# A change to a kernel

A Trainium2 kernel in raw Bass. Each change is traced through the code before it is run; then its result is given, and at the end why.

## The inputs

From the reference program:

~~~python
kernel_name = 'mk_early_fusion_d2_tok_img1024_r4_3d11f0'
~~~

The reference program's inputs, by name, type and shape:

~~~text
x: float32 [16, 3, 128, 128]
txt: float32 [16, 77, 256]
L0_tok_Wp: float32 [256, 768]
L0_tok_b: float32 [256]
L0_attn_Wq: float32 [256, 512]
L0_attn_Wkv: float32 [256, 1024]
L0_attn_Wo: float32 [512, 256]
L0_ffn_w_gate: float32 [256, 8]
L0_ffn_w_gate_up: float32 [8, 256, 2048]
L0_ffn_w_down: float32 [8, 1024, 256]
L1_attn_wq: float32 [256, 256]
L1_attn_wk: float32 [256, 256]
L1_attn_wv: float32 [256, 256]
L1_attn_wo_w: float32 [256, 256]
L1_attn_wo_b: float32 [256]
L1_ffn_attn_mask: bool [1024, 1024]
L1_ffn_Wg: float32 [256, 16]
L1_ffn_Wq: float32 [16, 256, 64]
L1_ffn_bq: float32 [16, 64]
L1_ffn_Wkv: float32 [16, 256, 128]
L1_ffn_bkv: float32 [16, 128]
L1_ffn_Wo: float32 [16, 64, 256]
L1_ffn_bo: float32 [256]
L1_ffn_ln_g: float32 [256]
L1_ffn_ln_b: float32 [256]
~~~

## The kernel

This version passes the check below. Parts that the changes do not touch are left out, as marked.

~~~python
import concourse.bass as bass
from concourse import mybir
from contextlib import ExitStack
IMAGES = 16
PATCHES = 64
TEXT = 77
SEQ = PATCHES + TEXT
D = 256
P = 128
KC = D // P
TILES = -(-IMAGES * SEQ // P)
ROWS = TILES * P
REST = SEQ - P
# ... lines 14 to 18 left out
HG = P // DH1
RQ = HG * REST
# ... lines 21 to 23 left out
EXPERTS = 8
# ... lines 25 to 30 left out
HF, DHF = 16, 64
POS = ROWS // IMAGES
GB = P // IMAGES
PAIRS = HF // 2
GROUPS = 3
GT = TILES // GROUPS
HT = GT // 2
EXPW = KC * 2 * F + FK * D
# ... lines 39 to 44 left out
class Count:
# ... lines 46 to 50 left out
    def enter(self, i, per):
        self.mark, self.per, self.off = self.n, per, i * per
    def leave(self, turns):
        assert self.n - self.mark == self.per, (self.n - self.mark, self.per)
        self.n, self.off = self.mark + self.per * turns, 0
def ds(start, size):
    return bass.ds(start, size)
# ... lines 58 to 60 left out
def fusion_kernel(nc, patches, txt, pos_table, row_vectors, w_tok, w_qkv0, w_o0, w_gate, w_gu, w_down,
                  w_qkv1, w_o1, rope, w_router, w_qkvf, b_qkvf, w_of, constants, out):
    f32, i32 = mybir.dt.float32, mybir.dt.int32
    ALU, ACT, X = mybir.AluOpType, mybir.ActivationFunctionType, mybir.AxisListType.X
    ctx = ExitStack()
    with ctx:
# ... lines 67 to 80 left out
        ao1_d = dram("attn1_scratch", [ROWS, D])
        x3_d = dram("x3_scratch", [ROWS, D])
        h3_d = dram("h3_scratch", [ROWS, D])
        aof_d = dram("aof_scratch", [POS * HF, D])
        psum = ctx.enter_context(nc.psum_tensor("psum", [P, 8, 512], f32))
        const = sb("const", [P, C_WIDTH])
        ident = const[:, C_IDENT:C_IDENT + P]
        tri = const[:, C_TRI:C_TRI + P]
        blockones = const[:, C_BLOCK:C_BLOCK + P]
# ... lines 90 to 97 left out
        rowv = sb("rowv", [P, 5, D])
        ones = sb("ones", [P, P])
        zeros = sb("zeros", [P, D])
        minus16 = sb("minus16", [P, 1])
        eps = sb("eps", [P, 1])
# ... lines 103 to 108 left out
        wexp = sb("wexp", [P, 2 * EXPW])
# ... lines 110 to 123 left out
        def S(name):
            if name not in sems:
                sems[name] = ctx.enter_context(nc.semaphore(name))
            return sems[name]
        def view(base, at, *shape):
            n = 1
            for x in shape:
                n *= x
            v = base[:, at:at + n]
            if len(shape) == 1:
                return v
            names = "abcd"[:len(shape)]
            return v.rearrange(f"p ({' '.join(names)}) -> p {' '.join(names)}", **dict(zip(names, shape)))
# ... lines 137 to 216 left out
        vraw = view(wexp, 4512, 2, 2 * HG * V1)
# ... lines 218 to 227 left out
        FIRST_AT, LAST_AT = (0, UNIT + 4 * REST), (4 * P, UNIT)
# ... lines 229 to 237 left out
        xg = view(big, TILES * D, TILES, D)
        xgs = view(wexp, 8960, GT, D)
        stg = view(work, 0, GT, 6)
        mvg = view(work, 40, GT, 2)
        rg = view(work, 56, GT)
        lg3 = view(work, 512, TILES, HF)
# ... lines 244 to 246 left out
        m3 = view(work, 1952, 3 * GB)
        sel = view(work, 1980, TILES, HF)
        selb = view(work, 2268, 2, GB, HF)
        sel_all = view(work, 2524, TILES, P)
        hgT = view(big, 2 * TILES * D, KC, HF, POS)
        x3T = view(work, 4828, 2, KC, P)
        wf = view(wexp, 0, 2, KC, 3, 2 * DHF)
        wof = view(wexp, 1536, 2, D)
        bf = view(wexp, 2048, PAIRS, 3)
# ... lines 256 to 262 stand in the diff
        rf = view(wexp, 4048, 2)
        aofm = view(wexp, 4052, 2, 2, D)
        aofr = view(wexp, 5076, 2, 2, D)
# ... lines 266 to 272 stand in the diff
            return bass.AP(rows_d.tensor, 0, [[D, POS], [SEQ * D, IMAGES], [1, D]])
        ROWS_X2, ROWS_X1, ROWS_A1, ROWS_X3 = (TILES * n for n in range(4))
        PRODUCT_O1, PRODUCT_ROUTER = (TILES * n for n in range(1, 3))
        RESIDUAL_3 = GT
        ROOT_3, ROOT_4, ROOT_5 = GROUPS, GROUPS + TILES // 2, 2 * GROUPS + TILES // 2
# ... lines 278 to 283 stand in the diff
            "gmix_ready",
            "ys_slot_ready",
            "v1_ones",
# ... lines 287 to 295 left out
        def _(sp):
            sp.dma_start(wtok_sb, w_tok).then_inc(S("tables_ld"), 16)
            sp.dma_start(posb, pos_table).then_inc(S("tables_ld"), 16)
            sp.dma_start(rowv[:, :, :], row_vectors).then_inc(S("tables_ld"), 16)
            with sp.Fori(0, IMAGES // 4) as i:
                for s in range(2):
                    t = 2 * i + s
                    sp.wait_ge(S("tok_ps"), t + 1)
                    sp.dma_start(pt[:, s, :, :], patches[ds(t, 1), :, :, :].rearrange("o p k n -> p (o k) n")).then_inc(S(f"pt_ld{s}"), 16)
# ... lines 305 to 309 left out
            sp.dma_start(wo_sb[:, :, :], w_o0).then_inc(S("weights_ld"), 16)
            sp.dma_start(wgate_sb[:, :, :], w_gate).then_inc(S("weights_ld"), 16)
            sp.dma_start(wrout_sb[:, :, :], w_router).then_inc(S("weights_ld"), 16)
            sp.dma_start(aof_d[SEQ * HF:POS * HF, :], zeros[0:(POS - SEQ) * HF, :]).then_inc(S("zero_st"), 16)
            with sp.Fori(0, TILES // 2) as i:
                for s in range(2):
                    t = 2 * i + s
                    sp.wait_ge(S("v0_ready"), t + 2)
                    sp.dma_start(v0_d[ds(t * P, P), :], vst[:, s, :]).then_inc(S(f"v0_st{s}"), 16)
# ... lines 319 to 321 left out
            sp.dma_start(wqkv1_sb, w_qkv1).then_inc(S("weights_ld"), 16)
            sp.dma_start(wo1_sb, w_o1).then_inc(S("weights_ld"), 16)
            sp.wait_ge(S("qkT_ready"), 2 * TILES + 2)
            for b in range(IMAGES):
# ... lines 326 to 329 left out
                sp.dma_start(vrest[:, s, :], v0_d[b * SEQ + P:b * SEQ + P + KR, :].unsqueeze(0).to_broadcast([CH0, KR, INNER])).then_inc(S(f"v0_ld{s}"), 16)
            sp.wait_ge(S("dve_did"), DID["tables_ready"])
            for e in range(EXPERTS):
                end = sp.value_load(pad_tab[0:1, e:e + 1], min_val=e * REGION, max_val=e * REGION + ROWS)
                sp.dma_start(xs_d[ds(end, P), :], zeros[:, :]).then_inc(S("zero_st"), 16)
            for r in range(RING):
                sp.wait_ge(S(f"xs_st{r}"), 32 * len(range(r, TILES, RING)))
            sp.wait_ge(S("zero_st"), 16 * (EXPERTS + 1))
            for j in range(SLOT_TILES):
# ... lines 339 to 341 left out
                sp.dma_start(xsl[:, s, :], xs_d[ds(row, P), :]).then_inc(S(f"xsl_ld{s}"), 16)
            with sp.Fori(0, TILES // 2) as i:
                for s in range(2):
                    t = 2 * i + s
                    sp.wait_ge(S("qkr_ready"), t + 1)
# ... lines 347 to 353 stand in the diff
                    sp.wait_ge(S("pv1_ps"), b + 1)
                    sp.dma_start(v1m[:, s, :, :], v1_d[ds(b * SEQ, P), :].rearrange("p (h v) -> p h v", h=H1)).then_inc(S(f"v1_ld{s}"), 16)
                    sp.dma_start(vraw[0:RQ, s, :], v1_d[ds(b * SEQ + P, REST), :].unsqueeze(0).to_broadcast([HG, REST, H1 * V1])).then_inc(S(f"v1_ld{s}"), 16)
# ... lines 357 to 363 stand in the diff
                    sp.wait_ge(S("rowsT_ps"), ROWS_A1 + t + 1)
                    sp.dma_start(a1T_in[:, s, :], ao1_d[ds(t * P, P), :]).then_inc(S(f"aT_ld{s}"), 16)
            with sp.Fori(0, GROUPS) as g:
                sp.wait_ge(S("x3_ready"), g + 1)
                sp.dma_start(x3_d[ds(g * GT * P, GT * P), :].rearrange("(t p) d -> p t d", p=P), x3[:, ds(g * GT, GT), :]).then_inc(S("x3_st"), 16)
            sp.wait_ge(S("x3_st"), 16 * GROUPS)
            for r in range(2):
                sp.sem_inc(S(f"xg_ld{r}"), 16 * HT)
            def load_rows(rows, rows_d, t, loaded):
                for n in range(HT):
                    sp.dma_start(rows[:, ds(t + n, 1), :].rearrange("p o d -> p (o d)"), by_position(rows_d)[ds((t + n) * GB, GB), :, :]).then_inc(loaded, 16)
            with sp.Fori(0, GROUPS) as g:
                for r in range(2):
                    sp.wait_ge(S(f"xg_ld{r}"), 16 * HT * (g + 1))
                    sp.sem_inc(S("passed"), 1)
                    load_rows(xg, x3_d, g * GT + r * HT, S(f"xg_ld{r}"))
            sp.wait_ge(S("h3_st"), 16)
# ... lines 381 to 396 stand in the diff
            for r in range(2):
                sp.sem_inc(S(f"aofl_ld{r}"), 16)
            with sp.Fori(0, GROUPS) as g:
                for r in range(2):
# ... lines 401 to 412 stand in the diff
                    nc.gpsimd.indirect_dma_start(xs_d, bass.IndirectOffsetOnAxis(slot[:, t, k:k + 1], 0), xn2(t), None).then_inc(S(f"xs_st{t % RING}"), 16)
            for n, (at, w_) in enumerate(((0, w_gu[0, :, 0:2048]), (2048, w_gu[0, :, 2048:4096]), (4096, w_down[0, :, :]))):
                pool.wait_ge(S("v0_ps"), 2 * n + 1)
                nc.gpsimd.dma_start(wraw0[:, at:at + 2048], w_).then_inc(S("wexp_ld"), 16)
# ... lines 417 to 424 left out
            for e in range(1, EXPERTS):
                at = ((e + 1) % 2) * EXPW
# ... lines 427 to 431 left out
                nc.gpsimd.tensor_copy(f32r(whigh[:, at:at + EXPW]), wraw).then_inc(S("split"), 1)
                pool.wait_ge(S("split"), e + 3)
                nc.gpsimd.tensor_tensor(f32r(wlow[:, at:at + EXPW]), wraw, whigh[:, at:at + EXPW], ALU.subtract).then_inc(S("wexp_ready"), 1)
# ... lines 435 to 440 left out
            for t in range(TILES):
                if t >= RING:
                    pool.wait_ge(S("combined"), t - RING + 1)
# ... lines 444 to 450 stand in the diff
                    pool.wait_ge(S("qkT1_ready"), b + 5)
                    pool.wait_ge(S("sr_ps"), b + 1)
                    nc.gpsimd.tensor_copy(q1[:, s, :, :], qkT1[:, 0:2, ds(b * SEQ, P)])
                    for g in range(2):
                        nc.gpsimd.tensor_tensor(kblk[:, s, g, :, :], qkT1[:, 2 + g, ds(b * SEQ, SEQ)].unsqueeze(1).to_broadcast([P, HG, SEQ]),
                                                headmask.unsqueeze(2).to_broadcast([P, HG, SEQ]), ALU.mult)
                    for g in range(2):
                        m = nc.gpsimd.tensor_tensor(qblk[:, s, g, :].rearrange("p (h i) -> p h i", h=HG),
                                                    qkT1[:, g, ds(b * SEQ + P, REST)].unsqueeze(1).to_broadcast([P, HG, REST]),
                                                    headmask.unsqueeze(2).to_broadcast([P, HG, REST]), ALU.mult)
                    m.then_inc(S("q1_ready"), 1)
                    pool.wait_ge(S(f"v1_ld{s}"), 32 * (i + 1))
                    pool.wait_ge(S("pv1_ps"), b + 1)
# ... lines 464 to 470 stand in the diff
            pool.wait_ge(S("rowsT_ps"), ROWS_X3 + TILES + 2)
            with pool.Fori(0, GROUPS) as g:
                for n in range(GT):
                    t = g * GT + n
                    pool.wait_ge(S("hg_ps"), t + 1)
                    nc.gpsimd.tensor_copy(xgs[:, n, :], xg[:, t, :]).then_inc(S("xgs_ready"), 1)
            pool.wait_ge(S("hgT_ready"), 2 * TILES + 4)
            with pool.Fori(0, PAIRS // 2) as i:
                for s in range(2):
# ... lines 480 to 495 stand in the diff
            for s in range(2):
                act.sem_inc(S(f"tok_st{s}"), 32)
            with act.Fori(0, IMAGES // 4) as i:
                for s in range(2):
                    t = 2 * i + s
                    act.wait_ge(S("tok_ready"), t + 3)
                    for r in range(2):
                        act.dma_start(h0_img[ds(2 * t + r, 1), 0:PATCHES, :].rearrange("o n d -> (o n) d"),
# ... lines 504 to 511 left out
            def root0(g):
                act.wait_ge(S("ln_stats"), g + 1)
                nc.scalar.activation(rstd[:, g * GT:(g + 1) * GT], mv[:, g * GT:(g + 1) * GT, 1], ACT.Sqrt).then_inc(S("ln_root"), 1)
# ... lines 515 to 523 left out
            def qkv_step(t, s, i, first=False, last=False):
# ... lines 525 to 535 left out
                nc.scalar.activation(snorm[:, s, :], ssum[:, s, :], ACT.Sqrt).then_inc(S("snorm_ready"), 1)
# ... lines 537 to 544 left out
            with act.Fori(2, TILES // 2 - 1) as i:
                qkv_step(2 * i + 1, 1, i)
# ... lines 547 to 553 stand in the diff
                    act.wait_ge(S("v0_ps"), b - 1)
                act.wait_ge(S("s0_ps"), 2 * b + 1)
                nc.scalar.activation(view(pm[:, s, Q0:Q0 + S0], 0, 2, 3 * SEQ), psum[:, 2:4, 0:3 * SEQ], ACT.Exp,
                                     bias=minus16[:, :], scale=16.0).then_inc(S("p0_ready"), 1)
                act.wait_ge(S("s0_ps"), 2 * b + 2)
                nc.scalar.activation(view(pm[:, s, 0:Q0], 0, 2, 2 * SEQ), psum[:, 0:2, 0:2 * SEQ], ACT.Exp,
                                     bias=minus16[:, :], scale=16.0).then_inc(S("p0_ready"), 1)
# ... lines 561 to 565 left out
            def first_reciprocal(b):
# ... lines 567 to 570 left out
                nc.scalar.activation(r0[:, s, :, :], r0[:, s, :, :], ACT.Exp, scale=-1.0).then_inc(S("r0_ready"), 1)
            def root2(t):
                act.wait_ge(S("var2_ready"), t + 2)
                nc.scalar.activation(rstd[:, t:t + 2], mv[:, t:t + 2, 1], ACT.Ln, bias=eps[:, :]).then_inc(S("log_ready"), 1)
                act.wait_ge(S("log_ready"), logs.next())
                nc.scalar.activation(rstd[:, t:t + 2], rstd[:, t:t + 2], ACT.Exp, scale=-0.5).then_inc(S("root2_ready"), 2)
# ... lines 577 to 604 left out
            nc.scalar.activation(gmix, gmix, ACT.Exp).then_inc(S("act_did"), 1)
# ... lines 606 to 618 left out
            def keep_y(j, s, i):
# ... lines 620 to 623 left out
                act.dma_start(ys_d[ds(j * P, P), :], yst[:, s, :]).then_inc(S(f"ys_st{s}"), 16)
# ... lines 625 to 640 left out
            def root1(p_):
                act.wait_ge(S("ln_stats"), ROOT_3 + p_ + 1)
                nc.scalar.activation(rstd[:, 2 * p_:2 * p_ + 2], mv[:, 2 * p_:2 * p_ + 2, 1], ACT.Sqrt, bias=eps[:, :]).then_inc(S("ln_root"), 1)
            def norm1(t):
                act.wait_ge(S("scale_ready"), t // 2 + 1)
                if t >= 2:
                    act.wait_ge(S("rowsT_ps"), ROWS_X1 + t + 1)
                nc.scalar.activation(xn[:, t % 2, :], h[:, t, :], ACT.Identity, bias=mv[:, t, 0:1], scale=rstd[:, t:t + 1]).then_inc(S("xn1_ready"), 1)
            def keep_qkT1(t):
                act.wait_ge(S("qkT1_ps"), t + 3)
                nc.scalar.activation(qkT1[:, :, ds(t * P, P)], psum[:, 6, :].rearrange("p (k n) -> p k n", k=4), ACT.Copy).then_inc(S("qkT1_ready"), 1)
# ... lines 652 to 677 left out
            keep_qkT1(TILES - 1)
            for s in range(2):
# ... lines 680 to 686 stand in the diff
                nc.scalar.activation(w, w, ACT.Exp, scale=DH1 ** -0.5).then_inc(S("p1_ready"), 1)
            def keep_wT(b, s, n):
                act.wait_ge(S("wT_ps"), 5 * b + n + 1)
# ... lines 690 to 694 left out
            def exp_rest(b):
                act.wait_ge(S("mr_ready"), b + 1)
                for g in range(2):
                    m = nc.scalar.activation(wr[0:RQ, g, :], psum[0:RQ, 7, g * SEQ:(g + 1) * SEQ], ACT.Exp, bias=mr[0:RQ, g:g + 1],
                                             scale=DH1 ** -0.5, accum_out=rr[0:RQ, g:g + 1])
# ... lines 700 to 705 left out
            def store_main(b, s):
                act.wait_ge(S("a1_ready"), b + 1)
                act.dma_start(ao1_d[ds(b * SEQ, P), :], a1m[:, s, :, :].rearrange("p h v -> p (h v)")).then_inc(S(f"a1_st{s}"), 16)
            def store_rest(b, s):
                act.wait_ge(S("a1r_ready"), b + 2)
                for g in range(2):
                    act.dma_start(ao1_d[ds(b * SEQ + P, REST), g * P:(g + 1) * P].rearrange("q (h d) -> h q d", h=HG), a1r[0:RQ, s, g, :]).then_inc(S(f"a1r_st{s}"), 16)
# ... lines 713 to 741 left out
            def root4(g):
                act.wait_ge(S("ln_stats"), ROOT_4 + g + 1)
                nc.scalar.activation(rg, mvg[:, :, 1], ACT.Sqrt).then_inc(S("ln_root"), 1)
# ... lines 745 to 758 left out
            act.wait_ge(S("h3_ready"), GROUPS)
            act.dma_start(h3_d.rearrange("(t p) d -> p t d", p=P), h[:, :, :]).then_inc(S("h3_st"), 16)
            act.wait_ge(S("dve_did"), DID["lg3_ready"])
            nc.scalar.activation(lg3, lg3, ACT.Exp).then_inc(S("act_did"), 1)
            act.sem_inc(S("hgT_ready"), 4)
            with act.Fori(0, TILES // 2) as i:
                for s in range(2):
                    t = 2 * i + s
                    act.wait_ge(S("hg_ps"), t + 5)
                    for k in range(KC):
                        nc.scalar.activation(hgT[:, k, :, ds(t * GB, GB)].rearrange("p h b -> p b h"),
# ... lines 770 to 803 stand in the diff
            def step(ins):
                ins.then_inc(S("dve_step"), 1)
                dve.wait_ge(S("dve_step"), c.next())
            def root_tiles(lo, hi, n):
                for t in range(lo, hi):
                    m = nc.vector.bn_aggr(mv[:, t, :], st6[:, t, :])
                step(m)
                step(nc.vector.tensor_scalar(mv[:, lo:hi, 1], mv[:, lo:hi, 1], 1e-5, None, ALU.add))
                dve.sem_inc(S("ln_stats"), 1)
                dve.wait_ge(S("ln_root"), n)
                step(nc.vector.reciprocal(rstd[:, lo:hi], rstd[:, lo:hi]))
            def normed(out_, t):
                return nc.vector.tensor_scalar(out_, h[:, t, :], mv[:, t, 0:1], rstd[:, ds(t, 1)], ALU.subtract, ALU.mult)
            dve.wait_ge(S("tables_ld"), 48)
            step(nc.vector.tensor_tensor(posb, posb, rowv[:, 0, :], ALU.add))
# ... lines 819 to 841 left out
            def low_x0T(t, s):
                dve.wait_ge(S("xT_ready"), t + 3)
                nc.vector.tensor_tensor(f32r(x0Tl[:, s, :, :]), psum[:, 5, 0:D].rearrange("p (k n) -> p k n", k=KC), xTh[:, s, :, :],
                                        ALU.subtract).then_inc(S("xTl_ready"), 1)
            def qk_step(t, s, ahead=2):
# ... lines 847 to 852 left out
                nc.vector.tensor_reduce(ssum[:, s, :], sq.rearrange("p (g d) -> p g d", d=DH0), X, ALU.add).then_inc(S("ssum_ready"), 1)
# ... lines 854 to 857 left out
                nc.vector.tensor_tensor(qkn[:, s, :].rearrange("p (g d) -> p g d", d=DH0),
                                        psum[:, 2 * s:2 * s + 2, :].rearrange("p a (g d) -> p (a g) d", d=DH0),
                                        snorm[:, s, :].unsqueeze(2).to_broadcast([P, 16, DH0]), ALU.mult).then_inc(S("qkn_ready"), 1)
# ... lines 861 to 914 left out
            def choose(t, n=2):
                rows, shape = slice(t, t + n), [P, n, EXPERTS]
# ... lines 917 to 929 left out
            def give_slots(t, n=2):
                rows = slice(t, t + n)
# ... lines 932 to 1082 left out
            def scale1(p_):
                rows = slice(2 * p_, 2 * p_ + 2)
                dve.wait_ge(S("ln_root"), ROOT_3 + p_ + 1)
                step(nc.vector.reciprocal(rstd[:, rows], rstd[:, rows]))
                nc.vector.scalar_tensor_tensor(out=mv[:, rows, 0], in0=mv[:, rows, 0], scalar=-1.0, in1=rstd[:, rows],
                                               op0=ALU.mult, op1=ALU.mult).then_inc(S("scale_ready"), 1)
# ... lines 1089 to 1136 left out
            def divide_main(b, s, turn):
# ... lines 1138 to 1141 left out
                nc.vector.tensor_tensor(a1m[:, s, :, :], pv[:, :, 0:DH1], rs1.unsqueeze(2).to_broadcast([P, H1, DH1]), ALU.mult).then_inc(S("a1_ready"), 1)
            def divide_rest(b, s, turn):
# ... lines 1144 to 1149 left out
                nc.vector.tensor_tensor(a1r[0:RQ, s, :, :], a1r[0:RQ, s, :, :], rr[0:RQ, :].unsqueeze(2).to_broadcast([RQ, 2, DH1]), ALU.mult).then_inc(S("a1r_ready"), 1)
            def image1_dve(b, s, turn, first=False, last=False):
# ... lines 1152 to 1156 left out
                if not last:
# ... lines 1158 to 1163 left out
            with dve.Fori(0, IMAGES // 2 - 1) as i:
                c.enter(i, 18)
                image1_dve(2 * i + 1, 1, i)
                image1_dve(2 * i + 2, 0, i + 1)
# ... lines 1168 to 1174 stand in the diff
                    m = nc.vector.bn_aggr(mvg[:, n, :], stg[:, n, :])
                step(m)
                step(nc.vector.tensor_scalar(mvg[:, :, 1], mvg[:, :, 1], 1e-5, None, ALU.add))
                dve.sem_inc(S("ln_stats"), 1)
                dve.wait_ge(S("ln_root"), before + g + 1)
                step(nc.vector.reciprocal(rg, rg))
            with dve.Fori(0, GROUPS) as g:
                c.enter(g, 5)
# ... lines 1183 to 1188 left out
                for n in range(GT):
                    m = nc.vector.bn_stats(stg[:, n, :], h[:, g * GT + n, :])
# ... lines 1191 to 1197 left out
            with dve.Fori(0, GROUPS) as g:
                for n in range(GT):
                    t = g * GT + n
                    if n % HT == 0:
                        dve.wait_ge(S(f"xg_ld{n // HT}"), 16 * HT * (g + 2))
                    dve.wait_ge(S("rowsT_ps"), ROWS_X3 + t - 1)
                    nc.vector.tensor_copy(xgs[:, n, :], xg[:, t, :]).then_inc(S("xgs_ready"), 1)
# ... lines 1205 to 1234 left out
            step(nc.vector.tensor_copy(sel, psum[:, 6, 0:TILES * HF].rearrange("p (t h) -> p t h", h=HF)))
            dve.sem_inc(S("sel_all_ready"), 2)
            def select_tile(t, s):
                dve.wait_ge(S("hg_ps"), t + 3)
                nc.vector.tensor_tensor(selb[:, s, :, :], sel[:, t, :].unsqueeze(1).to_broadcast([P, GB, HF]),
                                        headmask.unsqueeze(2).to_broadcast([P, GB, HF]), ALU.mult).then_inc(S("selb_ready"), 1)
            def keep_selection(t, s):
                dve.wait_ge(S("hg_ps"), t + 5)
                nc.vector.tensor_copy(sel_all[:, t, :], psum[:, 2 + s, 0:P]).then_inc(S("sel_all_ready"), 1)
            select_tile(0, 0)
            with dve.Fori(0, TILES // 2 - 1) as i:
                for s in range(2):
                    select_tile(2 * i + s + 1, 1 - s)
                    keep_selection(2 * i + s, s)
# ... lines 1249 to 1315 stand in the diff
            pe.wait_ge(S("tables_ld"), 48)
            with pe.Fori(0, IMAGES // 4) as i:
                for s in range(2):
# ... lines 1319 to 1379 left out
            def weights_of(s, ch, r):
                at = r * 2 * SEQ + ch * SEQ if ch < 2 else Q0 + r * 3 * SEQ + (ch - 2) * SEQ
                return pm[:, s, at:at + SEQ]
            def rest_of(s, r, lo, n):
                at = Q0 + r * 3 * SEQ + 2 * SEQ
# ... lines 1385 to 1524 left out
            before, ready, at = first, expert_of(1), place_of(1)
# ... lines 1526 to 1577 left out
            def transpose1(b, s, n):
# ... lines 1579 to 1582 left out
                if n < 4:
                    for hd in range(4):
                        at = FIRST_AT[n % 2] + hd * P
# ... lines 1586 to 1663 left out
            pe.wait_ge(S("weights_ld"), 16 * 3)
# ... lines 1665 to 1688 left out
            for n, rows in enumerate((P, P, 32)):
                m = nc.tensor.transpose(psum[:, 6, n * P:n * P + rows], oT[0:rows, n * P:(n + 1) * P], ident[0:rows, 0:rows])
# ... lines 1691 to 1694 left out
            with pe.Fori(0, GROUPS) as g:
                for n in range(GT):
# ... lines 1697 to 1700 left out
                    pe.wait_ge(S("hgT_ready"), 2 * t + 2)
                    selm = selb[:, s, :, :].rearrange("p b h -> p (b h)")
# ... lines 1703 to 1710 stand in the diff
                    for r in range(2):
                        for k in range(KC):
# ... lines 1713 to 1746 stand in the diff
    c = np.zeros((P, C_WIDTH), np.float32)
    r = np.arange(P)
    c[:, C_IDENT:C_IDENT + P] = np.eye(P)
    c[:, C_TRI:C_TRI + P] = r[:, None] < r[None, :]
    c[:, C_BLOCK:C_BLOCK + P] = r[:, None] // DHF == r[None, :] // DHF
# ... lines 1752 to 1755 left out
    c[:, C_REST:C_REST + 8] = (r[:, None] // REST == np.arange(8))
# ... lines 1757 to 1771 left out
def layouts(i):
# ... lines 1773 to 1785 left out
    bf = np.stack([i["L1_ffn_bq"], i["L1_ffn_bkv"][:, :DHF], i["L1_ffn_bkv"][:, DHF:]], 1)
    bf = bf.reshape(PAIRS, 2, 3, DHF).transpose(1, 3, 0, 2).reshape(P, PAIRS * 3)
    rowv = np.stack([i["L0_tok_b"], i["L1_attn_wo_b"], i["L1_ffn_bo"], i["L1_ffn_ln_g"], i["L1_ffn_ln_b"]])
# ... lines 1789 to 1814 left out
~~~

## The check

Each version is built for the chip and then run in the instruction-level simulator with its race detector on. The run must end, and the outputs must be finite and agree with the reference within bounds. A version can fail by a data race, a semaphore race, a deadlock, NaN or inf, wrong values, a read of memory that it has not written, or a refusal by the build. The simulator fills memory that was never written with NaN and refuses most reads of bytes that still belong to an earlier tile.

## Change 1, to the kernel above

~~~diff
--- before.py
+++ after.py
@@ -256,7 +256,7 @@
         hgp = view(wexp, 2072, 2, KC, 2, SEQ)
         qf = view(wexp, 3200, SEQ)
         kf = view(wexp, 3341, SEQ)
-        vf = view(wexp, 3482, SEQ)
+        vf = view(wexp, 10500, 2, SEQ)
         ef = view(wexp, 3623, SEQ)
         af = view(wexp, 3764, 2, SEQ)
         mf = view(wexp, 4046, 2)
@@ -266,7 +266,6 @@
         o1 = view(big, 0, GT, D)
         aofl = view(big, 2 * TILES * D, TILES, D)
         h3b = view(big, 3 * TILES * D, TILES, D)
-        sel_s = view(wexp, 7636, 2, P)
         AHEAD = 2
         LASTB = SEQ - (TILES - 1) * GB
         def by_position(rows_d):
@@ -278,6 +277,7 @@
         YG_FROM = 32 * (TILES // RING)
         TOTALS, PROBS_T, CHOICES = 1, 2, 3
         W0_HIGH, EXP_GATES, EXP_HEADS = 1, 2, 3
+        FILLS, VRAW_ZERO, H_BIAS = 4, 5, 6
         DID = {name: n + 1 for n, name in enumerate((
             "w0low_ready",
             "tables_ready",
@@ -347,7 +347,7 @@
                     sp.dma_start(rp[:, s, :, :], rope[:, ds(t, 1), :, :].rearrange("p o k n -> p (o k) n")).then_inc(S(f"rp_ld{s}"), 16)
             for s in range(2):
                 sp.wait_ge(S(f"v1_st{s}"), 16 * (TILES // 2 + 1))
-            sp.wait_ge(S("vraw_zero"), 1)
+            sp.wait_ge(S("pool_did"), VRAW_ZERO)
             with sp.Fori(0, IMAGES // 2) as i:
                 for s in range(2):
                     b = 2 * i + s
@@ -357,7 +357,7 @@
             for s in range(2):
                 sp.wait_ge(S(f"a1_st{s}"), 16 * (IMAGES // 2 + 1))
                 sp.wait_ge(S(f"a1r_st{s}"), 32 * (IMAGES // 2 + 1))
-            sp.wait_ge(S("a1_pad"), 16)
+            sp.wait_ge(S("zero_st"), 16 * (EXPERTS + 2))
             with sp.Fori(0, TILES // 2) as i:
                 for s in range(2):
                     t = 2 * i + s
@@ -381,16 +381,18 @@
             with sp.Fori(0, GROUPS) as g:
                 for r in range(2):
                     load_rows(h3b, h3_d, g * GT + r * HT, S("h3b_ld"))
-            sp.dma_start(bf, b_qkvf.rearrange("p (a b) -> p a b", a=PAIRS)).then_inc(S("bf_ld"), 16)
-            def load_pair(i, s):
-                p_ = 2 * i + s
+            sp.dma_start(bf, b_qkvf.rearrange("p (a b) -> p a b", a=PAIRS)).then_inc(S("weights_ld"), 16)
+            def load_wf(p_):
                 sp.wait_ge(S("qkvf_ps"), p_ + 1)
-                sp.dma_start(wf[:, s, :, :, :].rearrange("p k x n -> p (k x n)"), w_qkvf[ds(p_, 1), :, :].rearrange("o p n -> p (o n)")).then_inc(S(f"wf_ld{s}"), 16)
+                sp.dma_start(wf[:, p_ % 2, :, :, :].rearrange("p k x n -> p (k x n)"), w_qkvf[p_, :, :]).then_inc(S(f"wf_ld{p_ % 2}"), 16)
+            def load_wof(p_):
                 sp.wait_ge(S("aof_ps"), 2 * p_ + 2)
-                sp.dma_start(wof[:, s, :], w_of[ds(p_, 1), :, :].rearrange("o p n -> p (o n)")).then_inc(S(f"wof_ld{s}"), 16)
-            with sp.Fori(0, PAIRS // 2) as i:
-                for s in range(2):
-                    load_pair(i, s)
+                sp.dma_start(wof[:, p_ % 2, :], w_of[p_, :, :]).then_inc(S(f"wof_ld{p_ % 2}"), 16)
+            load_wf(0)
+            for p_ in range(PAIRS):
+                if p_ + 1 < PAIRS:
+                    load_wf(p_ + 1)
+                load_wof(p_)
             for s in range(2):
                 sp.wait_ge(S(f"aof_st{s}"), 32 * (PAIRS // 2 + 1))
             sp.wait_ge(S("zero_st"), 16 * (EXPERTS + 1))
@@ -401,12 +403,20 @@
                     sp.wait_ge(S(f"aofl_ld{r}"), 16 * (g + 1))
                     sp.dma_start(aofl[:, ds(g * GT + r * HT, HT), :],
                                  aof_d[ds((g * GT + r * HT) * P, HT * P), :].rearrange("(n p) d -> p n d", p=P)).then_inc(S(f"aofl_ld{r}"), 16)
+            for t in range(TILES):
+                sp.wait_ge(S("out_ready"), t + 1)
+                if t < TILES - 1:
+                    sp.dma_start(out.rearrange("s b d -> b s d")[t * GB:(t + 1) * GB, :, :], o1[:, t % GT, :]).then_inc(S(f"out_st{t % GT}"), 16)
+                else:
+                    sp.dma_start(out.rearrange("s b d -> b s d")[SEQ - LASTB:SEQ, :, :], o1[0:LASTB * IMAGES, t % GT, :]).then_inc(S(f"out_st{t % GT}"), 16)
+            for n in range(GT):
+                sp.wait_ge(S(f"out_st{n}"), 16 * GROUPS)
         @block.gpsimd
         def _(pool):
-            nc.gpsimd.memset(zeros[:, :], 0.0).then_inc(S("fills"), 1)
-            nc.gpsimd.memset(ones[:, :], 1.0).then_inc(S("fills"), 1)
-            nc.gpsimd.memset(minus16[:, :], -16.0).then_inc(S("fills"), 1)
-            nc.gpsimd.memset(eps[:, :], 1e-5).then_inc(S("fills"), 1)
+            nc.gpsimd.memset(zeros[:, :], 0.0).then_inc(S("pool_did"), 1)
+            nc.gpsimd.memset(ones[:, :], 1.0).then_inc(S("pool_did"), 1)
+            nc.gpsimd.memset(minus16[:, :], -16.0).then_inc(S("pool_did"), 1)
+            nc.gpsimd.memset(eps[:, :], 1e-5).then_inc(S("pool_did"), 1)
             def scatter(t):
                 pool.wait_ge(S("slot_ready"), t + 1)
                 for k in range(2):
@@ -444,7 +454,7 @@
                 for k in range(2):
                     nc.gpsimd.indirect_dma_start(yg[:, k, t, :], None, ys_d, bass.IndirectOffsetOnAxis(ys_slot[:, t, k:k + 1], 0)).then_inc(S(f"xs_st{t % RING}"), 16)
             pool.wait_ge(S("qkT1_ready"), 5)
-            nc.gpsimd.memset(vraw, 0.0).then_inc(S("vraw_zero"), 1)
+            nc.gpsimd.memset(vraw, 0.0).then_inc(S("pool_did"), 1)
             with pool.Fori(0, IMAGES // 2) as i:
                 for s in range(2):
                     b = 2 * i + s
@@ -464,7 +474,7 @@
                     nc.gpsimd.tensor_tensor(vdiag[:, s, :, :, :], vraw[:, s, :].rearrange("p (g h v) -> p g h v", g=2, h=HG),
                                             restmask.unsqueeze(1).unsqueeze(3).to_broadcast([P, 2, HG, V1]), ALU.mult).then_inc(S("vdiag_ready"), 1)
             pool.wait_ge(S("xn1_ready"), TILES)
-            nc.gpsimd.tensor_tensor(h[:, :, :], h[:, :, :], rowv[:, 1, :].unsqueeze(1).to_broadcast([P, TILES, D]), ALU.add).then_inc(S("h_bias"), 1)
+            nc.gpsimd.tensor_tensor(h[:, :, :], h[:, :, :], rowv[:, 1, :].unsqueeze(1).to_broadcast([P, TILES, D]), ALU.add).then_inc(S("pool_did"), 1)
             with pool.Fori(0, GROUPS) as g:
                 pool.wait_ge(S("x3_ready"), g + 1)
                 nc.gpsimd.tensor_tensor(h[:, ds(g * GT, GT), :], h[:, ds(g * GT, GT), :], rowv[:, 4, :].unsqueeze(1).to_broadcast([P, GT, D]), ALU.add).then_inc(S("h3_ready"), 1)
@@ -480,16 +490,14 @@
                     p_ = 2 * i + s
                     pool.wait_ge(S("qkvf_ps"), p_ + 1)
                     nc.gpsimd.tensor_copy(hgp[:, s, :, :, :], hgT[:, :, ds(2 * p_, 2), 0:SEQ]).then_inc(S("hgp_ready"), 1)
-            with pool.Fori(0, TILES // 2) as i:
-                for s in range(2):
-                    t = 2 * i + s
-                    pool.wait_ge(S("yf_ps"), t + 1)
-                    nc.gpsimd.tensor_copy(sel_s[:, s, :], sel_all[:, t, :]).then_inc(S("sel_ready"), 1)
+            for t in range(TILES):
+                pool.wait_ge(S("o1_ready"), t + 1)
+                nc.gpsimd.tensor_tensor(o1[:, t % GT, :], o1[:, t % GT, :], h3b[:, t, :], ALU.add).then_inc(S("out_ready"), 1)
         @block.scalar
         def _(act):
             act.wait_ge(S("pt_ld1"), 16)
             act.dma_start(h0_img[:, PATCHES:SEQ, :], txt).then_inc(S("h0_st"), 16)
-            act.wait_ge(S("fills"), 4)
+            act.wait_ge(S("pool_did"), FILLS)
             act.dma_start(h0_d[IMAGES * SEQ:ROWS, :], zeros[0:ROWS - IMAGES * SEQ, :]).then_inc(S("h0_st"), 16)
             act.dma_start(const[:, :], constants).then_inc(S("w0_ld"), 16)
             act.dma_start(wqkv_sb, w_qkv0).then_inc(S("w0_ld"), 16)
@@ -547,7 +555,7 @@
                 qkv_step(2 * i + 2, 0, i + 1)
             qkv_step(TILES - 1, 1, TILES // 2 - 1, last=True)
             keep_qkT(TILES - 1)
-            act.wait_ge(S("fills"), 4)
+            act.wait_ge(S("pool_did"), FILLS)
             def exp0(b):
                 s = b % 2
                 if b >= 2:
@@ -680,7 +688,7 @@
                 act.sem_inc(S(f"a1_st{s}"), 16)
                 act.sem_inc(S(f"a1r_st{s}"), 32)
             act.sem_inc(S("wT_ready"), 2)
-            act.dma_start(ao1_d[IMAGES * SEQ:ROWS, :], zeros[0:ROWS - IMAGES * SEQ, :]).then_inc(S("a1_pad"), 16)
+            act.dma_start(ao1_d[IMAGES * SEQ:ROWS, :], zeros[0:ROWS - IMAGES * SEQ, :]).then_inc(S("zero_st"), 16)
             def exp1(b, s, u):
                 act.wait_ge(S("s1_read"), 4 * b + u + 3)
                 w = wts[:, s, u // 2, (u % 2) * UNIT:(u % 2 + 1) * UNIT]
@@ -770,34 +778,35 @@
                                              psum[:, s, k * P:(k + 1) * P].rearrange("p (b h) -> p b h", b=GB), ACT.Copy).then_inc(S("hgT_ready"), 1)
             for s in range(2):
                 act.sem_inc(S(f"aof_st{s}"), 32)
-            with act.Fori(0, PAIRS // 2) as i:
-                for s in range(2):
-                    p_ = 2 * i + s
-                    act.wait_ge(S("mf_ready"), p_ + 1)
-                    act.wait_ge(S("af_ready"), p_ + 1)
-                    nc.scalar.activation(ef, psum[:, 2, 0:SEQ], ACT.Exp, bias=mf[:, s:s + 1], scale=DHF ** -0.5, accum_out=rf[:, s:s + 1]).then_inc(S("ef_ready"), 1)
-                    act.wait_ge(S("aof_ready"), 2 * p_ + 4)
-                    aof_bh = aof_d.rearrange("(b h) d -> b h d", h=HF)
-                    act.dma_start(aof_bh[0:P, ds(2 * p_, 2), :], aofm[:, s, :, :]).then_inc(S(f"aof_st{s}"), 16)
-                    act.dma_start(aof_bh[P:SEQ, ds(2 * p_, 2), :], aofr[0:REST, s, :, :]).then_inc(S(f"aof_st{s}"), 16)
-            out_bs = out.rearrange("s b d -> b s d")
-            for s in range(2):
-                act.sem_inc(S(f"out_st{s}"), 16)
-            def store_group(g, last=False):
-                act.wait_ge(S("ln_stats"), ROOT_5 + g + 1)
-                nc.scalar.activation(rg, mvg[:, :, 1], ACT.Sqrt).then_inc(S("ln_root"), 1)
-                for n in range(GT):
-                    t = g * GT + n
-                    act.wait_ge(S("o1_ready"), t + 5)
-                    if last and n == GT - 1:
-                        act.dma_start(out_bs[SEQ - LASTB:SEQ, :, :], o1[0:LASTB * IMAGES, n, :]).then_inc(S(f"out_st{n % 2}"), 16)
-                    else:
-                        act.dma_start(out_bs[ds(t * GB, GB), :, :], o1[:, n, :]).then_inc(S(f"out_st{n % 2}"), 16)
-            with act.Fori(0, GROUPS - 1) as g:
-                store_group(g)
-            store_group(GROUPS - 1, last=True)
-            for s in range(2):
-                act.wait_ge(S(f"out_st{s}"), 16 * (TILES // 2 + 1))
+            aof_bh = aof_d.rearrange("(b h) d -> b h d", h=HF)
+            def store_pair(p_):
+                s = p_ % 2
+                act.wait_ge(S("aof_ready"), 2 * p_ + 4)
+                act.dma_start(aof_bh[0:P, 2 * p_:2 * p_ + 2, :], aofm[:, s, :, :]).then_inc(S(f"aof_st{s}"), 16)
+                act.dma_start(aof_bh[P:SEQ, 2 * p_:2 * p_ + 2, :], aofr[0:REST, s, :, :]).then_inc(S(f"aof_st{s}"), 16)
+            for p_ in range(PAIRS):
+                s = p_ % 2
+                act.wait_ge(S("mf_ready"), p_ + 1)
+                act.wait_ge(S("af_ready"), p_ + 1)
+                nc.scalar.activation(ef, psum[:, 2 + s, 0:SEQ], ACT.Exp, bias=mf[:, s:s + 1], scale=DHF ** -0.5, accum_out=rf[:, s:s + 1]).then_inc(S("ef_ready"), 1)
+                if p_:
+                    store_pair(p_ - 1)
+            store_pair(PAIRS - 1)
+            def root5(p_):
+                act.wait_ge(S("ln_stats"), ROOT_5 + p_ + 1)
+                at = 2 * p_ % GT
+                nc.scalar.activation(rg[:, at:at + 2], mvg[:, at:at + 2, 1], ACT.Sqrt, bias=eps[:, :]).then_inc(S("ln_root"), 1)
+            def norm5(p_):
+                act.wait_ge(S("scale_ready"), TILES // 2 + p_ + 1)
+                for t in (2 * p_, 2 * p_ + 1):
+                    if t >= GT:
+                        act.wait_ge(S(f"out_st{t % GT}"), 16 * (t // GT))
+                    nc.scalar.activation(o1[:, t % GT, :], psum[:, t % GT, 0:D], ACT.Identity, bias=mvg[:, t % GT, 0:1], scale=rg[:, t % GT:t % GT + 1]).then_inc(S("y_read"), 1)
+            root5(0)
+            for p_ in range(1, TILES // 2):
+                root5(p_)
+                norm5(p_ - 1)
+            norm5(TILES // 2 - 1)
         @block.vector
         def _(dve):
             c = Count()
@@ -1168,7 +1177,7 @@
                 c.leave(IMAGES // 2 - 1)
             image1_dve(IMAGES - 1, 1, IMAGES // 2 - 1, last=True)
             divide_main(IMAGES - 1, 1, IMAGES // 2 - 1)
-            dve.wait_ge(S("h_bias"), 1)
+            dve.wait_ge(S("pool_did"), H_BIAS)
             def group_root(before, g):
                 dve.sem_inc(S("passed"), 1)
                 for n in range(GT):
@@ -1249,67 +1258,74 @@
             select_tile(TILES - 1, 1)
             keep_selection(TILES - 2, 0)
             keep_selection(TILES - 1, 1)
-            dve.wait_ge(S("bf_ld"), 16)
+            dve.wait_ge(S("weights_ld"), 16 * 6)
             dve.sem_inc(S("vf_ready"), 2)
             dve.sem_inc(S("af_ready"), 1)
             dve.sem_inc(S("aof_ready"), 2)
             def bias(p_, x):
                 return bf[:, ds(p_, 1), x:x + 1].rearrange("p a b -> p (a b)")
-            def add_biases(p_, s):
+            def add_biases(p_):
+                s = p_ % 2
                 dve.wait_ge(S("qkvf_ps"), p_ + 3)
                 qkv = psum[:, s, 0:3 * SEQ].rearrange("p (x n) -> p x n", x=3)
                 step(nc.vector.tensor_scalar(qf, qkv[:, 0, :], bias(p_, 0), None, ALU.add))
                 nc.vector.scalar_tensor_tensor(out=kf, in0=qkv[:, 1, :], scalar=bias(p_, 1), in1=qf, op0=ALU.add, op1=ALU.mult).then_inc(S("kf_ready"), 1)
-                nc.vector.tensor_scalar(vf, qkv[:, 2, :], bias(p_, 2), None, ALU.add).then_inc(S("vf_ready"), 1)
-            def weigh(p_, s):
+                nc.vector.tensor_scalar(vf[:, s, :], qkv[:, 2, :], bias(p_, 2), None, ALU.add).then_inc(S("vf_ready"), 1)
+            def best_of(p_):
+                s = p_ % 2
                 dve.wait_ge(S("attf_ps"), p_ + 1)
-                step(nc.vector.tensor_reduce(mf[:, s:s + 1], psum[:, 2, 0:SEQ], X, ALU.max))
+                step(nc.vector.tensor_reduce(mf[:, s:s + 1], psum[:, 2 + s, 0:SEQ], X, ALU.max))
                 nc.vector.tensor_scalar(mf[:, s:s + 1], mf[:, s:s + 1], -(DHF ** -0.5), None, ALU.mult).then_inc(S("mf_ready"), 1)
+            def weigh(p_):
+                s = p_ % 2
                 dve.wait_ge(S("ef_ready"), p_ + 1)
                 step(nc.vector.reciprocal(rf[:, s:s + 1], rf[:, s:s + 1]))
                 dve.wait_ge(S("vf_ready"), p_ + 3)
                 dve.wait_ge(S("aof_ps"), 2 * p_ + 2)
-                nc.vector.scalar_tensor_tensor(out=af[:, s, :], in0=ef, scalar=rf[:, s:s + 1], in1=vf, op0=ALU.mult, op1=ALU.mult).then_inc(S("af_ready"), 1)
-            def add_out_bias(p_, s, i):
-                dve.wait_ge(S(f"aof_st{s}"), 32 * (i + 1))
+                nc.vector.scalar_tensor_tensor(out=af[:, s, :], in0=ef, scalar=rf[:, s:s + 1], in1=vf[:, s, :], op0=ALU.mult, op1=ALU.mult).then_inc(S("af_ready"), 1)
+            def add_out_bias(p_):
+                s = p_ % 2
+                dve.wait_ge(S(f"aof_st{s}"), 32 * (p_ // 2 + 1))
                 for n, (o_, rows, bank) in enumerate(((aofm, P, 4), (aofr, REST, 6))):
                     dve.wait_ge(S("aof_ps"), 2 * p_ + n + 5)
                     nc.vector.tensor_tensor(o_[0:rows, s, :, :], psum[0:rows, bank:bank + 2, 0:D],
                                             rowv[0:rows, 2, :].unsqueeze(1).to_broadcast([rows, 2, D]), ALU.add).then_inc(S("aof_ready"), 1)
-            def pair_dve(p_, s, i, last=False):
-                weigh(p_, s)
-                if not last:
-                    dve.wait_ge(S("af_ready"), p_ + 2)
-                    add_biases(p_ + 1, 1 - s)
-                add_out_bias(p_, s, i)
-            add_biases(0, 0)
-            with dve.Fori(0, PAIRS // 2 - 1) as i:
-                c.enter(i, 6)
-                pair_dve(2 * i, 0, i)
-                pair_dve(2 * i + 1, 1, i)
-                c.leave(PAIRS // 2 - 1)
-            pair_dve(PAIRS - 2, 0, PAIRS // 2 - 1)
-            pair_dve(PAIRS - 1, 1, PAIRS // 2 - 1, last=True)
-            dve.sem_inc(S("y_read"), GT)
-            dve.sem_inc(S("o1_ready"), 4)
+            add_biases(0)
+            for p_ in range(PAIRS):
+                best_of(p_)
+                if p_ + 1 < PAIRS:
+                    add_biases(p_ + 1)
+                if p_:
+                    add_out_bias(p_ - 1)
+                weigh(p_)
+            add_out_bias(PAIRS - 1)
+            dve.wait_ge(S("af_ready"), PAIRS + 1)
             dve.wait_ge(S("h3b_ld"), 16 * TILES)
-            with dve.Fori(0, GROUPS) as g:
-                c.enter(g, 4)
-                for n in range(GT):
-                    dve.wait_ge(S("yf_ps"), g * GT + n + 3)
-                    m = nc.vector.bn_stats(stg[:, n, :], psum[:, n, 0:D])
+            def stats5(p_):
+                for t in (2 * p_, 2 * p_ + 1):
+                    dve.wait_ge(S("yf_ps"), t + 1)
+                    m = nc.vector.bn_stats(stg[:, t % GT, :], psum[:, t % GT, 0:D])
                 step(m)
-                group_root(ROOT_5, g)
-                for s in range(2):
-                    dve.wait_ge(S(f"out_st{s}"), 16 * HT * g + 16)
-                for n in range(GT):
-                    nc.vector.scalar_tensor_tensor(out=o1[:, n, :], in0=psum[:, n, 0:D], scalar=mvg[:, n, 0:1], in1=rowv[:, 3, :],
-                                                   op0=ALU.subtract, op1=ALU.mult).then_inc(S("y_read"), 1)
-                dve.wait_ge(S("y_read"), (g + 2) * GT)
-                for n in range(GT):
-                    nc.vector.scalar_tensor_tensor(out=o1[:, n, :], in0=o1[:, n, :], scalar=rg[:, n:n + 1], in1=h3b[:, g * GT + n, :],
-                                                   op0=ALU.mult, op1=ALU.add).then_inc(S("o1_ready"), 1)
-                c.leave(GROUPS)
+                for t in (2 * p_, 2 * p_ + 1):
+                    m = nc.vector.bn_aggr(mvg[:, t % GT, :], stg[:, t % GT, :])
+                m.then_inc(S("ln_stats"), 1)
+            def scale5(p_):
+                rows = slice(2 * p_ % GT, 2 * p_ % GT + 2)
+                dve.wait_ge(S("ln_root"), ROOT_5 + p_ + 1)
+                step(nc.vector.reciprocal(rg[:, rows], rg[:, rows]))
+                nc.vector.scalar_tensor_tensor(out=mvg[:, rows, 0], in0=mvg[:, rows, 0], scalar=-1.0, in1=rg[:, rows],
+                                               op0=ALU.mult, op1=ALU.mult).then_inc(S("scale_ready"), 1)
+            def gain5(p_):
+                for t in (2 * p_, 2 * p_ + 1):
+                    dve.wait_ge(S("y_read"), t + 1)
+                    nc.vector.tensor_tensor(o1[:, t % GT, :], o1[:, t % GT, :], rowv[:, 3, :], ALU.mult).then_inc(S("o1_ready"), 1)
+            for p_ in range(TILES // 2 + 2):
+                if p_ < TILES // 2:
+                    stats5(p_)
+                if 1 <= p_ <= TILES // 2:
+                    scale5(p_ - 1)
+                if p_ >= 2:
+                    gain5(p_ - 2)
         @block.tensor
         def _(pe):
             pe.sem_inc(S("tok_ps"), 2)
@@ -1703,8 +1719,9 @@
                     for k in range(KC):
                         nc.tensor.matmul(psum[:, s, k * P:(k + 1) * P], xgs[:, n, k * P:(k + 1) * P], selm, start=True, stop=True)
                     nc.tensor.transpose(psum[:, 2 + s, 0:P], selm, ident).then_inc(S("hg_ps"), 1)
-            def qkvf_pair(p_, s, i):
-                pe.wait_ge(S(f"wf_ld{s}"), 16 * (i + 1))
+            def qkvf_pair(p_):
+                s = p_ % 2
+                pe.wait_ge(S(f"wf_ld{s}"), 16 * (p_ // 2 + 1))
                 pe.wait_ge(S("hgp_ready"), p_ + 1)
                 pe.wait_ge(S("vf_ready"), p_ + 1)
                 for x in range(3):
@@ -1713,34 +1730,32 @@
                             m = nc.tensor.matmul(psum[64 * r:64 * r + 64, s, x * SEQ:(x + 1) * SEQ], wf[:, s, k, x, 64 * r:64 * r + 64], hgp[:, s, k, r, :],
                                                  start=(k == 0), stop=(k == KC - 1))
                 m.then_inc(S("qkvf_ps"), 1)
-            def pair_pe(p_, s, i, i_next, last=False):
-                pe.wait_ge(S("kf_ready"), p_ + 1)
-                nc.tensor.matmul(psum[:, 2, 0:SEQ], blockones, kf, start=True, stop=True).then_inc(S("attf_ps"), 1)
-                if not last:
-                    qkvf_pair(p_ + 1, 1 - s, i_next)
-                pe.wait_ge(S(f"wof_ld{s}"), 16 * (i + 1))
+            def heads_out(p_):
+                s = p_ % 2
+                pe.wait_ge(S(f"wof_ld{s}"), 16 * (p_ // 2 + 1))
                 pe.wait_ge(S("af_ready"), p_ + 2)
                 pe.wait_ge(S("aof_ready"), 2 * p_ + 2)
                 for lo, n, bank in ((0, P, 4), (P, REST, 6)):
                     for r in range(2):
                         m = nc.tensor.matmul(psum[0:n, bank + r, 0:D], af[64 * r:64 * r + 64, s, lo:lo + n], wof[64 * r:64 * r + 64, s, :], start=True, stop=True)
                     m.then_inc(S("aof_ps"), 1)
-            qkvf_pair(0, 0, 0)
-            with pe.Fori(0, PAIRS // 2 - 1) as i:
-                pair_pe(2 * i, 0, i, i)
-                pair_pe(2 * i + 1, 1, i, i + 1)
-            pair_pe(PAIRS - 2, 0, PAIRS // 2 - 1, PAIRS // 2 - 1)
-            pair_pe(PAIRS - 1, 1, PAIRS // 2 - 1, 0, last=True)
-            pe.sem_inc(S("yf_ps"), 2)
-            with pe.Fori(0, GROUPS) as g:
-                for n in range(GT):
-                    t = g * GT + n
-                    pe.wait_ge(S("y_read"), t + 1)
-                    nc.tensor.matmul(psum[:, n, 0:D], ident, xg[:, t, :], start=True, stop=False)
-                    if n % HT == 0:
-                        pe.wait_ge(S(f"aofl_ld{n // HT}"), 16 * (g + 2))
-                    pe.wait_ge(S("sel_ready"), t + 1)
-                    nc.tensor.matmul(psum[:, n, 0:D], sel_s[:, n % 2, :], aofl[:, t, :], start=False, stop=True).then_inc(S("yf_ps"), 1)
+            qkvf_pair(0)
+            qkvf_pair(1)
+            for p_ in range(PAIRS):
+                pe.wait_ge(S("kf_ready"), p_ + 1)
+                nc.tensor.matmul(psum[:, 2 + p_ % 2, 0:SEQ], blockones, kf, start=True, stop=True).then_inc(S("attf_ps"), 1)
+                if p_:
+                    heads_out(p_ - 1)
+                if p_ + 2 < PAIRS:
+                    qkvf_pair(p_ + 2)
+            heads_out(PAIRS - 1)
+            for t in range(TILES):
+                if t >= GT:
+                    pe.wait_ge(S("y_read"), t - GT + 1)
+                nc.tensor.matmul(psum[:, t % GT, 0:D], ident, xg[:, t, :], start=True, stop=False)
+                if t % HT == 0:
+                    pe.wait_ge(S(f"aofl_ld{t // HT % 2}"), 16 * (t // GT + 2))
+                nc.tensor.matmul(psum[:, t % GT, 0:D], sel_all[:, t, :], aofl[:, t, :], start=False, stop=True).then_inc(S("yf_ps"), 1)
 _OUTS = [((IMAGES, SEQ, D), "float32")]
 def shape_constants():
     import numpy as np
~~~

### Trace

1. The hunks in order.
 - Views: `vf` becomes two slots at wexp 10500, and `sel_s` goes. `FILLS, VRAW_ZERO, H_BIAS = 4, 5, 6` are added.
 - SP: `vraw_zero` becomes `pool_did`, and `a1_pad` becomes the tenth `zero_st`. `bf` counts on `weights_ld`. The wf/wof loads are unrolled with wf one ahead. Output stores move here, on `out_st0..5`.
 - Pool: fills, vraw and h bias count on `pool_did`. The sel copy is replaced by `o1 += h3b`, which raises `out_ready`.
 - ACT: the exp reads bank 2+s, stores lag one pair, and `root5`/`norm5` read banks 0..5.
 - DVE: the order is now best_of, add_biases, add_out_bias, weigh. `stats5`/`scale5`/`gain5` follow.
 - PE: `qkvf_pair` runs two ahead, attf uses banks 2/3, and the final product reads `sel_all` directly.

2. Constants. SEQ = 141 and 16·141 = 2256, so TILES = 18, GT = 6, HT = 3, GB = 8, PAIRS = 8 and LASTB = 5. `w_gu` has 4096 columns and `w_down` 2048, so EXPW = 6144 and wexp is 12288 wide.

3. Does the new `vf` fit? It covers 10500..10782. `xgs` starts at 8960 and holds 1536, so it ends at 10496. No printed view live in this phase overlaps. Earlier views in left-out lines cannot be judged, but DVE writes `vf` only after `qkvf_ps`, which follows `hgp_ready` and so all earlier Pool work.

4. `pool_did`: the Pool increments in program order are four fills, vraw and h bias, giving 4, 5 and 6. Each wait names its own position. One engine raises the semaphore, in order.

5. `zero_st`: aof_d plus eight xs stores give 144, and ACT's pad gives 160. Can the pad meet SP's first wait for 144? ACT issues it after `keep_qkT1(TILES - 1)`, which depends on the rope loads through `qkT1_ps`. SP issues those loads after that wait, so it cannot. The later wait for 144 follows SP's own wait for 160.

6. `weights_ld`: the printed loads are wo, wgate, wrout, wqkv1 and wo1, and bf makes six, so `16 * 6` matches. Left-out SP lines could hold another load, but nothing printed says so. bf is issued after `h3_st`, which lies behind x3, hence after wqkv1 and wo1 were consumed.

7. Pair loop, first trips.
 - PE runs qkvf(0) and qkvf(1). The second needs `vf_ready` ≥ 2, which is DVE's initial 2, and bank 1 is free because Pool's hgp copy waited `hgT_ready` 2·18+4.
 - qkvf(2) needs `vf_ready` ≥ 3, so vf(0) has read bank 0.
 - SP's order is wf0, wf1, wof0, wf2, wof1, wf3, wof2, wf4. wof2 waits `aof_ps` ≥ 6, which is heads_out(0) over an initial 4, as DVE's `2 * p_ + n + 5` implies.
 - heads_out(0) precedes qkvf(3), whose wf3 is issued before wof2. qkvf(4) follows heads_out(1), so wf4 can arrive. No cycle.

8. A middle trip, p = 3.
 - DVE best_of(3) needs attf(3), which needs kf(3) from DVE's trip 2.
 - add_biases(4) needs qkvf(4), issued by PE in trip 2. It overwrites `kf` after `attf_ps` ≥ 4, so attf(3) has read it.
 - add_out_bias(2) needs heads_out(2), which PE runs after attf(3) with `af_ready` ≥ 4, from weigh(2). It also needs `aof_st0` ≥ 64, and ACT issued store_pair(0) after exp(1).
 - ACT exp(3) waits `af_ready` ≥ 4, so `ef` is free. Only then does store_pair(2) wait, so weigh(3)'s `ef_ready` cannot be blocked by it.
 - Does attf(3) overwrite bank 3 under exp(1)? PE passed heads_out(1) in trip 2 with `af_ready` ≥ 3, meaning weigh(1), which waited `ef_ready` ≥ 2. Ordered.

9. The slots `mf`, `rf`, `af` and `vf` alternate. `af` slot s is rewritten after `aof_ps` ≥ 2p+2, which is heads_out(p-2). `vf` slot s is rewritten by add_biases(p+1) after weigh(p-1), with the `step` wait of best_of(p) between them. The read of `vf` waits `vf_ready` ≥ p+3, and `qf` and `rf` go through `step`. The last trip skips add_biases, and heads_out(7) follows weigh(7).

10. Final product: tiles 0..5 have no `y_read` wait. Are banks 0..5 free? PE passed `af_ready` ≥ 9, so vf(6), vf(7), exp(6) and exp(7) are done, which frees banks 0..3. Banks 4 and 5 hold heads_out(7), read by add_out_bias(7). Before tile 4, PE waits `aofl_ld0` ≥ 32. SP issues that load only after every `aof_st` reached 160, and ACT's last store needed `aof_ready` ≥ 18. So the bank collision the Trainium skill warns of on its PSUM page is kept out.

11. `sel_all` is read by PE with no wait of its own. DVE wrote it before the add_biases whose `kf_ready` PE awaited, and the skill's PSUM page gives VectorE a strict FIFO. The operand is a [128,128] SBUF stationary, which is legal. For tile 6, PE waits `y_read` ≥ 1, so both bank-0 readers are finished.

12. LayerNorm counts: ROOT_5 = 6 + 9 = 15, which is the sum of 3, 9 and 3 earlier roots. `scale_ready` stands at 9 after scale1, and norm5(0) waits 10.
 - DVE runs stats5(0); stats5(1), scale5(0); stats5(2), scale5(1), gain5(0).
 - ACT runs root5(0), root5(1), norm5(0), root5(2), norm5(1).
 - Trip 3: stats5(3) needs `yf_ps` ≥ 8, so `y_read` ≥ 2, which norm5(0) supplies. It then overwrites `mvg` 0 and 1, already read by norm5(0).
 - norm5(3) waits `out_st0` ≥ 16. That store follows gain5(0) and Pool's add, neither of which needs norm5(3).
 - The end: root5(8), norm5(7), norm5(8); scale5(8), gain5(7), then gain5(8). All complete.

13. Values: the bias is −mean·rstd and the scale is rstd, with eps added inside Sqrt. Then the row-3 gain applies, then `h3b`, which already holds the row-4 shift. Rows are `2 * p_ % GT` = 0, 2, 4. `eps` was filled before ACT's FILLS wait.

14. `h3b` is now read by Pool without `h3b_ld`. DVE waits `16 * TILES` before any gain5, whose `o1_ready` Pool waits on. GpSimd touches SBUF only here.

15. `o1` slots: ACT rewrites slot t%6 after `out_st` 16·(t//6). Each slot gets three stores, and SP ends on 48. The last store covers positions 136..140 with 80 rows. The new `o1_ready`, `y_read` and `yf_ps` thresholds drop exactly the initial increments that were removed. Of the waits belonging to removed blocks, `sel_ready` and `bf_ld` have none left in the printed lines.

16. Weighing: no fault was found. The riskiest access is PE's write of banks 4 and 5 at tiles 4 and 5, closed by `pe.wait_ge(S(f"aofl_ld{t // HT % 2}"), 16 * (t // GT + 2))`. What doubt remains lies in left-out uses of `weights_ld` and of wexp. The forecast is that it should pass.

Verdict before the run: it passes the check (chance of passing: 84 in 100).

### Result

The version passed the check. It also gave the right result on a Trainium2 chip.

## Why change 1 passed

A near version failed with a semaphore race:

~~~text
SemaphoreRace: Activation (I-3845) waits for semaphore $166 out_st0 >= 16, which can be met by SP (I-1395) (incremented it to 16) and also by SP (I-1399) (incremented it to 32): on hardware the wait may pass after either.
~~~

From that version to this one (the hunks that bear on the fault; 11 others are left out):

~~~diff
--- before.py
+++ after.py
@@ -406,15 +407,15 @@
                 sp.wait_ge(S("out_ready"), t + 1)
                 if t < TILES - 1:
-                    sp.dma_start(out.rearrange("s b d -> b s d")[t * GB:(t + 1) * GB, :, :], o1[:, t % GT, :]).then_inc(S(f"out_st{t % 2}"), 16)
+                    sp.dma_start(out.rearrange("s b d -> b s d")[t * GB:(t + 1) * GB, :, :], o1[:, t % GT, :]).then_inc(S(f"out_st{t % GT}"), 16)
                 else:
-                    sp.dma_start(out.rearrange("s b d -> b s d")[SEQ - LASTB:SEQ, :, :], o1[0:LASTB * IMAGES, t % GT, :]).then_inc(S(f"out_st{t % 2}"), 16)
-            for s in range(2):
-                sp.wait_ge(S(f"out_st{s}"), 16 * (TILES // 2))
+                    sp.dma_start(out.rearrange("s b d -> b s d")[SEQ - LASTB:SEQ, :, :], o1[0:LASTB * IMAGES, t % GT, :]).then_inc(S(f"out_st{t % GT}"), 16)
+            for n in range(GT):
+                sp.wait_ge(S(f"out_st{n}"), 16 * GROUPS)
         @block.gpsimd
         def _(pool):
-            nc.gpsimd.memset(zeros[:, :], 0.0).then_inc(S("fills"), 1)
-            nc.gpsimd.memset(ones[:, :], 1.0).then_inc(S("fills"), 1)
-            nc.gpsimd.memset(minus16[:, :], -16.0).then_inc(S("fills"), 1)
-            nc.gpsimd.memset(eps[:, :], 1e-5).then_inc(S("fills"), 1)
+            nc.gpsimd.memset(zeros[:, :], 0.0).then_inc(S("pool_did"), 1)
+            nc.gpsimd.memset(ones[:, :], 1.0).then_inc(S("pool_did"), 1)
+            nc.gpsimd.memset(minus16[:, :], -16.0).then_inc(S("pool_did"), 1)
+            nc.gpsimd.memset(eps[:, :], 1e-5).then_inc(S("pool_did"), 1)
             def scatter(t):
                 pool.wait_ge(S("slot_ready"), t + 1)
@@ -1177,5 +1178,5 @@
             image1_dve(IMAGES - 1, 1, IMAGES // 2 - 1, last=True)
             divide_main(IMAGES - 1, 1, IMAGES // 2 - 1)
-            dve.wait_ge(S("h_bias"), 1)
+            dve.wait_ge(S("pool_did"), H_BIAS)
             def group_root(before, g):
                 dve.sem_inc(S("passed"), 1)
~~~

The easiest place to break was the reuse of an `o1` slot. ACT's `norm5` overwrites `o1[:, t % GT, :]` while SP's store of the tile six earlier may still read it. The line that keeps it right is `act.wait_ge(S(f"out_st{t % GT}"), 16 * (t // GT))`, with SP's store raising `out_st{t % GT}`.

Each semaphore then has at most one store in flight. For slot 0, the store of tile 6 follows `out_ready` 7, hence Pool's add, `gain5` and `norm5` of tile 6, and that `norm5` waited for 16. So only tile 0's store can bring `out_st0` to 16.

The near version counted on `out_st{t % 2}`. Tiles 0, 2 and 4 all raised `out_st0`, and nothing made the second store wait for ACT's test of 16 or for the first store to complete. The message names this: `out_st0 >= 16` can be met by I-1395 (to 16) and by I-1399 (to 32), likely the stores of tiles 0 and 2. The DMA page gives the rule: two DMAs in flight on one semaphore can fill the count before the first has landed, and completion is not FIFO per issuing engine. It asks for one semaphore per in-flight slot.

The trace in hindsight. The forecast was right. Step 15 decided it, though it only states the wait and the three stores per slot; it does not say why a single store can meet each value, which is what the near version lacked. `out_st` gets 3·16 = 48 per slot, and ACT's waits are 16 and 32; both recount correctly.

Step 10 says the `aofl_ld0` load comes "only after every `aof_st` reached 160": 32·(8/2+1) = 160, correct. Step 12's ROOT_5 = 2·3 + 9 = 15 is correct, and its call order matches the code. Step 1 has one false detail: it says that `root5` and `norm5` read banks 0..5, but `root5` reads `mvg` in SBUF and only `norm5` reads the banks. Nothing later in the trace rests on it.

Steps 3, 5, 6 and 12 leaned on left-out lines: earlier wexp views, the rope and weight consumers, unseen `weights_ld` loads, and the earlier root and scale calls. The passing run settles those doubts for the simulator.

To carry over. When buffer slots are stored by DMA and reused, check that each later store on a semaphore that a wait does not count is ordered after that wait, or after the completion of the stores that it counts; here one completion semaphore per slot gave this.
